# A change to a kernel

A Trainium2 kernel in Tile for eight cores. Each change is traced through the code before it is run; then its result is given, and at the end why.

## The inputs

From the reference program:

~~~python
kernel_name = 'mk_recurrent_d2_jaxref_r8_0e0e1d'
~~~

The reference program's inputs, by name, type and shape, before any split over the cores:

~~~text
L0_attn_x: bfloat16 [4, 1024, 128]
L0_attn_Wk: bfloat16 [128, 128]
L0_attn_Wq: bfloat16 [128, 128]
L0_attn_Wv: bfloat16 [128, 128]
L0_attn_Wa: bfloat16 [128, 128]
L0_attn_Wb: bfloat16 [128, 128]
L0_ffn_w1_w: bfloat16 [512, 128]
L0_ffn_w1_s: bfloat16 [512]
L0_ffn_w2_w: bfloat16 [512, 128]
L0_ffn_w2_s: bfloat16 [512]
L0_ffn_h1_w: bfloat16 [512, 512]
L0_ffn_h1_s: bfloat16 [512]
L0_ffn_h2_w: bfloat16 [512, 512]
L0_ffn_h2_s: bfloat16 [512]
L0_ffn_w3_w: bfloat16 [128, 512]
L0_ffn_w3_s: bfloat16 [128]
L1_attn_Wq: bfloat16 [128, 512]
L1_attn_bq: bfloat16 [512]
L1_attn_Wk: bfloat16 [128, 512]
L1_attn_bk: bfloat16 [512]
L1_attn_Wv: bfloat16 [128, 512]
L1_attn_bv: bfloat16 [512]
L1_attn_Wo: bfloat16 [512, 128]
L1_attn_bo: bfloat16 [128]
L1_attn_alpha: bfloat16 [8, 64]
L1_attn_aug_param: bfloat16 [1, 8, 64]
L1_attn_ln_scale: bfloat16 [128]
L1_attn_ln_bias: bfloat16 [128]
L1_ffn_W_qkv: bfloat16 [128, 384]
L1_ffn_b_qkv: bfloat16 [384]
L1_ffn_W_gate: bfloat16 [128, 8]
L1_ffn_b_gate: bfloat16 [8]
L1_ffn_W_experts: bfloat16 [8, 128, 128]
L1_ffn_b_experts: bfloat16 [8, 128]
~~~

## The kernel

This version passes the check below.

~~~python
from contextlib import ExitStack
import concourse.tile as tile
import concourse.bass as bass
from concourse import mybir
from concourse.libnrt import PhysicalAddress, get_dma_mask_from_physical, logical_to_physical_core_id
from concourse.kernels.custom_comms.operand import DstId, remote_transfer
AF = mybir.ActivationFunctionType
ALU = mybir.AluOpType
AX = mybir.AxisListType
ENG = mybir.EngineType
F32 = mybir.dt.float32
BF = mybir.dt.bfloat16
I32 = mybir.dt.int32
U32 = mybir.dt.uint32
UNSAFE = 4096.0 * 8.0
PIECES = (((0, 1), (0, 1, 2, 3)), ((2,), (1, 3)), ((2, 3), (0, 2)), ((3,), (1, 3)))
def input_shard_spec():
    return {"L0_attn_x": (("core_a", "core_b"), "hbm", None)}
def kernel(tc, ins, outs):
    nc = tc.nc
    V, S, G, T = nc.vector, nc.scalar, nc.gpsimd, nc.tensor
    out = outs[0].rearrange("b s d -> (b s) d").rearrange("(r p) d -> p r d", p=128)
    x = ins["L0_attn_x"]
    def bc(ap, shape):
        return ap.to_broadcast(shape)
    with tc.sbuf_pool(name="cst", bufs=1) as cp, tc.sbuf_pool(name="wrk", bufs=2) as wp, \
            ExitStack() as l0x, tc.psum_pool(name="ps", bufs=3) as ps, \
            tc.psum_pool(name="pm", bufs=2) as pmp:
        def sb(name, shape, dt=BF):
            return cp.tile(shape, dt, name=name)
        l0p = l0x.enter_context(tc.sbuf_pool(name="l0", bufs=1))
        def sb0(name, shape, dt=BF):
            return l0p.tile(shape, dt, name=name)
        def psS():
            return ps.tile([128, 2, 512], F32, name="psS", tag="S")
        keep = [0]
        def psm(shape=(128, 512), dt=F32):
            pm = pmp.tile(list(shape), dt, name="psm", tag="m")
            for _ in range(keep[0]):
                T.matmul(pm[:], wz[:, 0:128], wz[:], start=True, stop=True)
            keep[0] = 0
            return pm
        def W(n, f, *a):
            def go():
                keep[0] = n
                f(*a)
            return go
        xin = sb("xin", [128, 4, 128])
        nc.sync.dma_start(out=xin[:], in_=x[0].rearrange("(t p) d -> p t d", t=4))
        wz = sb("wz", [128, 512])
        V.memset(wz[:], 0.0)
        eps0 = sb("eps0", [128, 1], F32)
        V.memset(eps0[:], 1e-5)
        junk = sb("junk", [128, 4], F32)
        def load(eng, name, shape, src, dt=BF, mk=sb):
            t = mk("w_" + name, shape, dt)
            eng.dma_start(out=t[:], in_=src)
            return t
        r4 = "(p c) i -> p c i"
        w1n = load(S, "w1", [128, 4, 128], ins["L0_ffn_w1_w"].rearrange(r4, c=4), mk=sb0)
        w2n = load(S, "w2", [128, 4, 128], ins["L0_ffn_w2_w"].rearrange(r4, c=4), mk=sb0)
        wq0 = load(nc.sync, "wq0", [128, 128], ins["L0_attn_Wq"][:, :], mk=sb0)
        wa0 = load(nc.sync, "wa0", [128, 128], ins["L0_attn_Wa"][:, :], mk=sb0)
        wk0 = load(nc.sync, "wk0", [128, 128], ins["L0_attn_Wk"][:, :], mk=sb0)
        wb0 = load(nc.sync, "wb0", [128, 128], ins["L0_attn_Wb"][:, :], mk=sb0)
        h1n = load(nc.sync, "h1", [128, 4, 512], ins["L0_ffn_h1_w"].rearrange(r4, c=4), mk=sb0)
        scb = sb("scb", [128, 5, 4])
        for k, nm in enumerate(["w1_s", "w2_s", "h1_s", "h2_s"]):
            nc.sync.dma_start(out=scb[:, k, :], in_=ins["L0_ffn_" + nm].rearrange("(p c) -> p c", c=4))
        wv0 = load(nc.sync, "wv0", [128, 128], ins["L0_attn_Wv"][:, :], mk=sb0)
        h2n = load(nc.sync, "h2", [128, 4, 512], ins["L0_ffn_h2_w"].rearrange(r4, c=4), mk=sb0)
        w3n = load(nc.sync, "w3", [128, 512], ins["L0_ffn_w3_w"][:, :], mk=sb0)
        nc.sync.dma_start(out=scb[:, 4, 0:1], in_=ins["L0_ffn_w3_s"].rearrange("(p c) -> p c", c=1))
        wqkv = load(nc.sync, "wqkv", [128, 384], ins["L1_ffn_W_qkv"][:, :])
        rows = sb("rows", [1, 640])
        R_BQKV, R_BG, R_BO = 0, 384, 512
        for off, src in [(R_BQKV, ins["L1_ffn_b_qkv"]), (R_BG, ins["L1_ffn_b_gate"]), (R_BO, ins["L1_attn_bo"])]:
            n = src.shape[0]
            nc.sync.dma_start(out=rows[0:1, off:off + n], in_=src[None, :])
        pcb = sb("pcb", [128, 5, 4])
        for k, src in enumerate([ins["L1_attn_bq"], ins["L1_attn_bk"], ins["L1_attn_bv"]]):
            nc.sync.dma_start(out=pcb[:, k, :], in_=src.rearrange("(p c) -> p c", c=4))
        nc.sync.dma_start(out=pcb[:, 3, :], in_=ins["L1_attn_alpha"].rearrange("h d -> (h d)").rearrange("(p c) -> p c", c=4))
        nc.sync.dma_start(out=pcb[:, 4, :], in_=ins["L1_attn_aug_param"].rearrange("o h d -> (o h d)").rearrange("(p c) -> p c", c=4))
        wq1 = load(nc.sync, "wq1", [128, 512], ins["L1_attn_Wq"][:, :])
        wk1 = load(nc.sync, "wk1", [128, 512], ins["L1_attn_Wk"][:, :])
        wv1 = load(nc.sync, "wv1", [128, 512], ins["L1_attn_Wv"][:, :])
        alb = sb("alb", [128, 512])
        nc.sync.dma_start(out=alb[:], in_=ins["L1_attn_alpha"].rearrange("h d -> (h d)")[None, :].to_broadcast([128, 512]))
        wg = load(nc.sync, "wg", [128, 8], ins["L1_ffn_W_gate"][:, :])
        we = load(nc.sync, "we", [128, 8, 128], ins["L1_ffn_W_experts"].rearrange("e d f -> d e f"))
        wo = load(nc.sync, "wo", [128, 4, 128], ins["L1_attn_Wo"].rearrange(r4, c=4))
        bexp = sb("bexp", [128, 128])
        G.memset(bexp[:].bitcast(F32), 0.0)
        nc.sync.dma_start(out=bexp[0:8, :], in_=ins["L1_ffn_b_experts"][:, :])
        lnb = sb("lnb", [128, 256])
        nc.sync.dma_start(out=lnb[:, 0:128], in_=ins["L1_attn_ln_scale"][None, :].to_broadcast([128, 128]))
        nc.sync.dma_start(out=lnb[:, 128:256], in_=ins["L1_attn_ln_bias"][None, :].to_broadcast([128, 128]))
        ident = sb("ident", [128, 128])
        G.memset(ident[:], 1.0)
        G.affine_select(out=ident[:], in_=ident[:], compare_op=ALU.is_equal, fill=0.0, base=0, pattern=[[-1, 128]], channel_multiplier=1)
        ones = sb("ones", [128, 128])
        G.memset(ones[:], 1.0)
        u = sb0("u", [128, 8, 129])
        G.memset(u[:, :, 128:129], 2.0)
        mhalf = sb("mhalf", [128, 4], F32)
        G.memset(mhalf[:], -0.5)
        zer4 = sb("zer4", [128, 4], F32)
        G.memset(zer4[:], 0.0)
        wpad = sb("wpad", [128, 2, 16, 32])
        G.memset(wpad[:].bitcast(F32), 0.0)
        brow = sb("brow", [1, 2, 16, 32])
        G.memset(brow[:].bitcast(F32), 0.0)
        vpad = sb("vpad", [128, 8, 16, 32])
        G.memset(vpad[:].bitcast(F32), 0.0)
        G.memset(vpad[:, :, :, 8:9], 1.0)
        ind = sb("ind", [128, 8])
        G.memset(ind[:], 0.125)
        G.affine_select(out=ind[:], in_=ind[:], compare_op=ALU.is_ge, fill=0.0, base=0, pattern=[[-16, 8]], channel_multiplier=1)
        G.affine_select(out=ind[:], in_=ind[:], compare_op=ALU.is_ge, fill=0.0, base=15, pattern=[[16, 8]], channel_multiplier=-1)
        indT = sb("indT", [128, 128])
        G.memset(indT[:], 1.0)
        G.affine_select(out=indT[:], in_=indT[:], compare_op=ALU.is_ge, fill=0.0, base=0, pattern=[[1, 128]], channel_multiplier=-16)
        G.affine_select(out=indT[:], in_=indT[:], compare_op=ALU.is_ge, fill=0.0, base=15, pattern=[[-1, 128]], channel_multiplier=16)
        sel = sb("sel", [128, 8, 128])
        G.memset(sel[:], 1.0)
        G.affine_select(out=sel[:], in_=sel[:], compare_op=ALU.is_equal, fill=0.0, base=0, pattern=[[-1, 8], [0, 128]], channel_multiplier=1)
        iota = sb("iota", [128, 4, 8], F32)
        G.iota(iota[:], pattern=[[0, 4], [1, 8]], base=0, channel_multiplier=0, allow_small_or_imprecise_dtypes=True)
        e0 = sb("e0", [128, 128])
        G.memset(e0[:].bitcast(F32), 0.0)
        G.memset(e0[0:1, :], 1.0)
        atcT = sb("atcT", [128, 2, 512])
        G.memset(atcT[:].bitcast(F32), 0.0)
        rowp = sb("rowp", [128, 264])
        G.memset(rowp[:].bitcast(F32), 0.0)
        dp32 = sb("dp32", [128, 4, 512], F32)
        dpow = sb("dpow", [128, 4, 512])
        wv1s = sb("wv1s", [128, 512])
        woh = sb("woh", [128, 4, 128])
        lsb = sb("lsb", [128, 256], F32)
        peerN = sb("peerN", [128, 512])
        peerT = sb("peerT", [128, 512])
        sin = sb("sin", [128, 4], F32)
        gath = [sb(f"gath{i}", [128, 8, len(ts), 32 * len(gs)]) for i, (gs, ts) in enumerate(PIECES)]
        def evac(eng, dst, src):
            if eng is V:
                V.tensor_copy(dst, src)
            else:
                S.copy(dst, src)
        def transp(dst, blocks, eng):
            pt = psm((128, len(blocks), 128), BF)
            for k, b in enumerate(blocks):
                T.transpose(pt[:, k, :], b, ident[:])
            evac(eng, dst, pt[:])
        with tc.collective(replica_groups=[list(range(8))], shared_outs=[peerN[:], peerT[:], sin[:]] + [t[:] for t in gath], sems=3 + len(PIECES)) as cc:
            sem_n, sem_x, sem_s = cc.sems[0:3]
            sem_g = cc.sems[3:]
            def arms(engines=(ENG.Pool,), n=128):
                for arm in tc.SwitchCoreId(list(engines), n=n):
                    r = arm.logical % 8
                    base = arm.logical % 128 - r
                    odd = arm.node_id_4 & 1 if n == 512 else 0
                    def to(k, arm=arm, base=base, odd=odd):
                        ph = logical_to_physical_core_id(base + k, odd, trn_type="TRN2")
                        pa = PhysicalAddress.from_phys(ph)
                        return [DstId(rid=arm.pa.rid, pnc=pa.pnc)], get_dma_mask_from_physical(arm.pa.phys % 128, ph)
                    yield r, to
            def swap(src, dst, sem):
                for r, to in arms():
                    d, m = to(r ^ 1)
                    cc.remote_dma_fused([remote_transfer(dst_ids=d, dma_engine_mask=m, remote_sem=sem.sem, src=src(r), dst=dst[:])])
                cc.wait_inc(sem, 16, acquire=[dst[:]])
            mx = ExitStack()
            mx.enter_context(tc.manual_schedule(engines={ENG.PE, ENG.Activation, ENG.DVE}))
            wt = psS()
            for k in range(6):
                T.matmul(wt[:, k % 2, :], wz[:, 0:128], wz[:], start=True, stop=True)
            S.activation(junk[:, 0:1], eps0[:], AF.Sqrt)
            def ln_stats(src, st, mv):
                for t in range(4):
                    V.bn_stats(st[:, t, :], src(t))
                for t in range(4):
                    V.bn_aggr(mv[:, t, :], st[:, t, :])
            def small(n):
                return sb("st" + n, [128, 4, 6], F32), sb("mv" + n, [128, 4, 2], F32), sb("rs" + n, [128, 4], F32), sb("nmr" + n, [128, 4], F32)
            xn0 = sb0("xn0", [128, 4, 128])
            xnT = sb("xnT", [128, 512])
            st, mv, rs, nmr = small("0")
            ln_stats(lambda t: xin[:, t, :], st, mv)
            S.activation(rs[:], mv[:, :, 1], AF.Sqrt, bias=eps0[:])
            V.reciprocal(rs[:], rs[:])
            for t in range(4):
                V.tensor_scalar(xn0[:, t, :], xin[:, t, :], mv[:, t, 0:1], rs[:, t:t + 1], ALU.subtract, ALU.mult)
            w1T = sb0("w1T", [128, 4, 128])
            w2T = sb0("w2T", [128, 4, 128])
            wbT = sb0("wbT", [128, 128])
            h1T = sb0("h1T", [128, 4, 512])
            h2T = sb0("h2T", [128, 4, 512])
            pw1 = ps.tile([128, 16, 128], BF, name="pw1", tag="S")
            pw2 = ps.tile([128, 16, 128], BF, name="pw2", tag="S")
            for c in range(4):
                T.transpose(pw1[:, c, :], w1n[:, c, :], ident[:])
            T.matmul(wt[:, 0, 0:128], wa0[:], wq0[:], start=True, stop=True)
            S.copy(w1T[:], pw1[:, 0:4, :])
            bT = sb0("bT", [128, 128])
            S.copy(bT[:], wt[:, 0, 0:128])
            S.activation(junk[:, 1:2], eps0[:], AF.Silu)
            for c in range(4):
                T.transpose(pw2[:, c, :], w2n[:, c, :], ident[:])
            T.matmul(wt[:, 1, 0:128], bT[:], wk0[:], start=True, stop=True)
            pm = psm((128, 4, 128), BF)
            for t in range(4):
                T.transpose(pm[:, t, :], xn0[:, t, :], ident[:])
            T.transpose(pw1[:, 4, :], wb0[:], ident[:])
            V.tensor_copy(w2T[:], pw2[:, 0:4, :])
            V.tensor_copy(xnT[:].rearrange("d (t p) -> d t p", t=4), pm[:])
            swap(lambda r: xnT[:], peerN, sem_n)
            amat = sb0("amat", [128, 128])
            S.copy(amat[:], wt[:, 1, 0:128])
            S.copy(wbT[:], pw1[:, 4, :])
            h0 = sb0("h0", [128, 4, 512])
            pas = {}
            def ffn1_mm(c):
                pas[c] = psS()
                T.matmul(pas[c][:, 0, :], w1T[:, c, :], xnT[:], start=True, stop=True)
                T.matmul(pas[c][:, 1, :], w2T[:, c, :], xnT[:], start=True, stop=True)
            sas = {}
            def ffn1_act(c):
                sas[c] = wp.tile([128, 512], F32, name="sa", tag="sa")
                S.activation(sas[c][:], pas[c][:, 0, :], AF.Silu, scale=scf[:, 0, c:c + 1])
            def ffn1_mul(c):
                V.scalar_tensor_tensor(h0[:, c, :], pas[c][:, 1, :], scf[:, 1, c:c + 1], sas[c][:], ALU.mult, ALU.mult)
            def wtr(wn, wT, c, eng):
                transp(wT[:, c, :].rearrange("p (o f) -> p o f", o=4), [wn[:, o, c::4] for o in range(4)], eng)
            scf = sb("scf", [128, 6, 4], F32)
            V.tensor_copy(scf[:, 0:4, :], scb[:, 0:4, :])
            w3sc = sb0("w3sc", [128, 1], F32)
            G.tensor_copy(w3sc[:], scb[:, 4, 0:1])
            wtr(h1n, h1T, 0, S)
            ffn1_mm(0)
            wtr(h1n, h1T, 1, V)
            ffn1_mm(1)
            ffn1_act(0)
            ffn1_mul(0)
            pt_ = psm()
            T.matmul(pt_[:], amat[:], xnT[:], start=True, stop=True)
            tT = sb0("tT", [128, 512])
            ffn1_act(1)
            wtr(h1n, h1T, 2, V)
            S.copy(tT[:], pt_[:])
            ffn1_mm(2)
            ffn1_mul(1)
            ffn1_act(2)
            ffn1_mul(2)
            ffn1_mm(3)
            ffn1_act(3)
            pm = psm()
            T.matmul(pm[:, 0:128], wv0[:], wbT[:], start=True, stop=True)
            wvb = sb0("wvb", [128, 128])
            S.copy(wvb[:], pm[:, 0:128])
            wtr(h1n, h1T, 3, S)
            S.activation(junk[:, 2:3], eps0[:], AF.Exp)
            pcf = sb("pcf", [128, 5, 4], F32)
            G.tensor_copy(pcf[:], pcb[:])
            dec = sb("dec", [128, 4], F32)
            halvesN = (xnT, peerN)
            es, prs = {}, []
            def score_mm(t):
                e = es[t] = psS()
                for j in range(2):
                    T.matmul(e[:, j, :], tT[:, t * 128:(t + 1) * 128], halvesN[j][:], start=True, stop=True)
            nms = {}
            def score_max(t):
                nms[t] = wp.tile([128, 1], F32, name="nm", tag="nm")
                V.tensor_reduce(nms[t][:], es[t][:].rearrange("p a b -> p (a b)"), AX.X, ALU.max, negate=True)
            def score_exp(t):
                pr = sb0(f"pr{t}", [128, 1024])
                S.activation(pr[:], es[t][:].rearrange("p a b -> p (a b)"), AF.Exp, bias=nms[t][:])
                prs.append(pr)
            def u_half(hh, eng):
                pm = psm((128, 4, 128))
                for t in range(4):
                    T.matmul(pm[:, t, :], halvesN[hh][:, t * 128:(t + 1) * 128], wvb[:], start=True, stop=True)
                evac(eng, u[:, hh * 4:hh * 4 + 4, 0:128], pm[:])
            hps = []
            def hidden_mm(pa, half, js=(0, 1)):
                for j in js:
                    co = 2 * half + j
                    for c in range(4):
                        T.matmul(pa[:, j, :], h1T[:, c, co * 128:(co + 1) * 128], h0[:, c, :], start=(c == 0), stop=(c == 3))
            def hidden_act(h, pa, half, k):
                for j in range(2):
                    co = 2 * half + j
                    S.activation(h[:, co, :], pa[:, j, :], AF.Gelu, scale=scf[:, k, co:co + 1])
            hA = sb0("hA", [128, 4, 512])
            hB = sb0("hB", [128, 4, 512])
            sraw = sb0("sraw", [128, 4, 128], F32)
            prTs, prP, sos = {}, {}, {}
            def attn_T(t):
                prP[t] = psm((128, 8, 128), BF)
                for k in range(8):
                    T.transpose(prP[t][:, k, :], prs[t][:, k * 128:(k + 1) * 128], ident[:])
            def attn_ev(t):
                prTs[t] = sb0(f"prT{t}", [128, 8, 128])
                V.tensor_copy(prTs[t][:], prP[t][:])
            def attn_out(t):
                sos[t] = psm((128, 129))
                for k in range(8):
                    T.matmul(sos[t][:], prTs[t][:, k, :], u[:, k, :], start=(k == 0), stop=(k == 7))
            def attn_rec(t):
                ri = wp.tile([128, 1], F32, name="ri", tag="ri")
                V.reciprocal(ri[:], sos[t][:, 128:129])
                return ri
            def attn_nrm(t):
                attn_scl(t, attn_rec(t))
            def attn_scl(t, ri):
                V.tensor_scalar(sraw[:, t, :], sos[t][:, 0:128], ri[:], None, ALU.mult)
            score_mm(0)
            ffn1_mul(3)
            score_max(0)
            score_mm(1)
            score_exp(0)
            score_max(1)
            u_half(0, V)
            wtr(h2n, h2T, 0, V)
            pha = psS()
            hidden_mm(pha, 0)
            score_exp(1)
            def mk_dpow(n):
                G.tensor_tensor(dp32[:, :, n:2 * n], dp32[:, :, 0:n], bc(dp32[:, :, n - 1:n], [128, 4, n]), ALU.mult)
            score_mm(2)
            score_max(2)
            wtr(h2n, h2T, 1, S)
            u_half(1, S)
            G.tensor_copy(wpad[:, :, :, 0:8], wqkv[:, 0:256].rearrange("p (s h d) -> p s h d", s=2, d=8))
            G.tensor_copy(brow[:, :, :, 0:8], rows[0:1, 0:256].rearrange("p (s h d) -> p s h d", s=2, d=8))
            G.memset(brow[:, 1, :, 8:9], 1.0)
            wsq = sb("wsq", [128, 256])
            G.tensor_tensor(wsq[:], wqkv[:, 0:256], wqkv[:, 0:256], ALU.mult)
            bsq = sb("bsq", [1, 256], F32)
            G.tensor_tensor(bsq[:], rows[0:1, 0:256], rows[0:1, 0:256], ALU.mult)
            S.activation(dec[:], pcf[:, 3, :], AF.Tanh, scale=0.5)
            omd = sb("omd", [128, 4], F32)
            G.tensor_scalar(omd[:], dec[:], -1.0, 1.0, ALU.mult, ALU.add)
            G.tensor_tensor(pcf[:, 2, :], pcf[:, 2, :], omd[:], ALU.mult)
            G.tensor_scalar(dec[:], dec[:], 0.5, 0.5, ALU.mult, ALU.add)
            haug = sb("haug", [128, 4], F32)
            G.tensor_scalar(haug[:], pcf[:, 4, :], 0.5, 0.0, ALU.mult, ALU.add)
            G.tensor_copy(rowp[0:1, 0:128], rows[0:1, R_BO:R_BO + 128])
            G.tensor_copy(rowp[0:1, 128:256], rows[0:1, 256:384])
            G.tensor_copy(rowp[0:1, 256:264], rows[0:1, R_BG:R_BG + 8])
            w3s = sb0("w3s", [128, 512])
            G.tensor_scalar(w3s[:], w3n[:], w3sc[:], 0.0, ALU.mult, ALU.add)
            G.tensor_scalar(woh[:], wo[:], 0.5, 0.0, ALU.mult, ALU.add)
            G.tensor_scalar(lsb[:], lnb[:], 0.5, 0.0, ALU.mult, ALU.add)
            score_exp(2)
            score_mm(3)
            score_max(3)
            score_exp(3)
            S.activation(junk[:, 3:4], eps0[:], AF.Gelu)
            wtr(h2n, h2T, 2, V)
            attn_T(0)
            attn_ev(0)
            hidden_act(hA, pha, 0, 2)
            phb = psS()
            hidden_mm(phb, 1, (0,))
            pmp_ = psm()
            for k in range(8):
                T.matmul(pmp_[:, k:k + 1], brow[0:1].rearrange("p s h d -> p (s h d)")[:, k * 128:(k + 1) * 128], ones[0:1, 0:1], start=True, stop=True)
            T.matmul(pmp_[0:1, 256:512], ones[:, 0:1], wsq[:], start=True, stop=True)
            bpad = sb("bpad", [128, 8], F32)
            isq8 = 8.0 ** -0.5
            mrow = sb("mrow", [128, 3, 512], F32)
            nrm = sb("nrm", [1, 64], F32)
            flag = sb("flag", [1, 1], I32)
            bmx = sb("bmx", [1, 1], F32)
            V.tensor_copy(bpad[:], pmp_[:, 0:8])
            V.tensor_reduce(nrm[:, 32:64], bsq[:].rearrange("p (h d) -> p h d", d=8), AX.X, ALU.add)
            V.tensor_reduce(nrm[:, 0:32], pmp_[0:1, 256:512].rearrange("p (h d) -> p h d", d=8), AX.X, ALU.add)
            G.tensor_scalar(bpad[:, 0:4], bpad[:, 0:4], isq8, 0.0, ALU.mult, ALU.add)
            G.tensor_scalar(nrm[:, 0:32], nrm[:, 0:32], 162.0, 0.0, ALU.mult, ALU.add)
            G.tensor_scalar(nrm[:, 32:64], nrm[:, 32:64], 5.1, 0.0, ALU.mult, ALU.add)
            G.tensor_tensor(nrm[:, 0:32], nrm[:, 0:32], nrm[:, 32:64], ALU.add)
            G.tensor_tensor(nrm[:, 0:16], nrm[:, 0:16], nrm[:, 16:32], ALU.mult)
            G.tensor_copy(mrow[:], bc(bpad[:, 1:4][:, :, None], [128, 3, 512]))
            hidden_mm(phb, 1, (1,))
            hidden_act(hA, phb, 1, 2)
            wtr(h2n, h2T, 3, V)
            arow = sb0("arow", [128, 512], F32)
            S.activation(arow[:], alb[:], AF.Tanh, scale=-0.5)
            G.tensor_scalar(arow[:], arow[:], 1.0, 1.0, ALU.mult, ALU.add)
            G.tensor_tensor(wv1s[:], arow[:], wv1[:], ALU.mult)
            G.tensor_copy(dp32[:, :, 0], dec[:])
            for n in range(8):
                mk_dpow(2 ** n)
            w3T = sb0("w3T", [128, 4, 128])
            attn_out(0)
            attn_T(1)
            attn_nrm(0)
            attn_ev(1)
            hsl = [slice(0, 2), slice(2, 4)]
            gth = sb0("gth", [128, 4, 128], F32)
            sg = sb0("sg", [128, 4, 128], F32)
            x1 = sb("x1", [128, 4, 128], F32)
            xn1 = sb("xn1", [128, 4, 128])
            xT = sb("xT", [128, 512])
            st1, mv1, rs1, _ = small("1")
            pbs, gps = {}, []
            def hb_mm(a_, bk):
                pb = psS()
                pbs[a_, bk] = pb
                for c in ((0, 1, 2), (3,)):
                    for j in range(2):
                        for c_ in c:
                            co = 2 * bk + j
                            T.matmul(pb[:, j, 0:256], h2T[:, c_, co * 128:(co + 1) * 128], hA[:, c_, a_ * 256:(a_ + 1) * 256], start=(c_ == 0), stop=(c_ == 3))
            def hb_act(a_, bk):
                for j in range(2):
                    co = 2 * bk + j
                    S.activation(hB[:, co, a_ * 256:(a_ + 1) * 256], pbs[a_, bk][:, j, 0:256], AF.Gelu, scale=scf[:, 3, co:co + 1])
            def g_mm(a_):
                gps.append(psS()[:, :, 0:128])
                for c in range(4):
                    for t in range(2):
                        tt = 2 * a_ + t
                        T.matmul(gps[a_][:, t, :], hB[:, c, tt * 128:(tt + 1) * 128], w3T[:, c, :], start=(c == 0), stop=(c == 3))
            def g_tanh(a_):
                S.activation(gth[:, hsl[a_], :], gps[a_], AF.Tanh, scale=0.5)
            def g_mul(a_):
                V.tensor_tensor(sg[:, hsl[a_], :], gps[a_], sraw[:, hsl[a_], :], ALU.mult)
            def g_act(a_):
                V.scalar_tensor_tensor(x1[:, hsl[a_], :], gth[:, hsl[a_], :], 1.0, sg[:, hsl[a_], :], ALU.add, ALU.mult)
            def g_add(a_, eng):
                eng.tensor_tensor(x1[:, hsl[a_], :], x1[:, hsl[a_], :], xin[:, hsl[a_], :], ALU.add)
            def g_bn(a_):
                for t in (2 * a_, 2 * a_ + 1):
                    V.bn_stats(st1[:, t, :], x1[:, t, :])
                for t in (2 * a_, 2 * a_ + 1):
                    V.bn_aggr(mv1[:, t, :], st1[:, t, :])
            def g_xn(a_):
                for t in (2 * a_, 2 * a_ + 1):
                    V.tensor_scalar(xn1[:, t, :], x1[:, t, :], mv1[:, t, 0:1], rs1[:, t:t + 1], ALU.subtract, ALU.mult)
            xps = []
            def g_T(a_):
                xps.append(psm((128, 256), BF))
                for t in range(2):
                    T.transpose(xps[a_][:, t * 128:(t + 1) * 128], xn1[:, 2 * a_ + t, :], ident[:])
            def warm(wt, k, n=512):
                for _ in range(k):
                    T.matmul(wt[:, 0, 0:n], wz[:, 0:128], wz[:, 0:n], start=True, stop=True)
            hb_mm(0, 0)
            hb_mm(0, 1)
            hb_act(0, 0)
            hb_act(0, 1)
            transp(w3T[:], [w3s[:, c::4] for c in range(4)], V)
            attn_T(2)
            attn_ev(2)
            attn_out(1)
            attn_nrm(1)
            hb_mm(1, 0)
            V.tensor_reduce(bmx[:], nrm[:, 0:16], AX.X, ALU.max)
            V.tensor_scalar(flag[:], bmx[:], UNSAFE, None, ALU.is_gt)
            attn_T(3)
            attn_ev(3)
            g_mm(0)
            hb_act(1, 0)
            g_tanh(0)
            hb_mm(1, 1)
            unsafe = nc.values_load(flag[0:1, 0:1], engines=(ENG.PE, ENG.DVE, ENG.Activation), min_val=0, max_val=1)
            hb_act(1, 1)
            S.activation(junk[:, 3:4], eps0[:], AF.Exp)
            attn_out(2)
            attn_out(3)
            def g_rs(a_):
                V.tensor_scalar(rs1[:, hsl[a_]], mv1[:, hsl[a_], 1], 1e-5, 0.0, ALU.add, ALU.add)
                G.tensor_tensor(rs1[:, hsl[a_]], rs1[:, hsl[a_]], mhalf[:, hsl[a_]], ALU.pow)
            g_mul(0)
            g_act(0)
            g_add(0, V)
            g_bn(0)
            g_rs(0)
            g_mm(1)
            ri2, ri3 = attn_rec(2), attn_rec(3)
            S.activation(sraw[:, 2, :], sos[2][:, 0:128], AF.Copy, scale=ri2[:])
            S.activation(sraw[:, 3, :], sos[3][:, 0:128], AF.Copy, scale=ri3[:])
            g_tanh(1)
            g_xn(0)
            g_mul(1)
            g_act(1)
            g_add(1, V)
            wt = psS()
            warm(wt, 6)
            g_T(0)
            S.copy(xT[:, 0:256], xps[0][:])
            qf = [sb(f"qf{g}", [128, 512]) for g in range(4)]
            kf = [sb(f"kf{g}", [128, 1024]) for g in range(4)]
            def kq_mm(pk, pq, g, tsl):
                T.matmul(pk, wpad[:, 1, 4 * g:4 * g + 4, :], xT[:, tsl], start=True, stop=True)
                T.matmul(pq, wpad[:, 0, 4 * g:4 * g + 4, :], xT[:, tsl], start=True, stop=True)
            def k_ev(pk, g, tsl):
                V.tensor_scalar(kf[g][:, tsl], pk, bpad[:, 4 + g:5 + g], None, ALU.add)
            def q_ev(pq, g, tsl):
                V.tensor_scalar(qf[g][:, tsl], pq, isq8, bpad[:, g:g + 1], ALU.mult, ALU.add)
            h0_, h1_ = slice(0, 256), slice(256, 512)
            warm(wt, 1)
            pw = psS()
            pq = psS()
            kq_mm(pw[:, 0, 0:256], pq[:, 0, 0:256], 0, h0_)
            warm(wt, 1)
            k_ev(pw[:, 0, 0:256], 0, h0_)
            S.activation(qf[0][:, h0_], pq[:, 0, 0:256], AF.Identity, bias=bpad[:, 0:1], scale=isq8)
            g_bn(1)
            g_rs(1)
            halves = (xT, peerT)
            def proj_q(g, eng=V):
                pm = psm()
                T.matmul(pm[:], wpad[:, 0, 4 * g:4 * g + 4, :], xT[:], start=True, stop=True)
                if eng is V:
                    V.scalar_tensor_tensor(qf[g][:], pm[:], isq8, mrow[:, g - 1, :], ALU.mult, ALU.add)
                else:
                    S.activation(qf[g][:], pm[:], AF.Identity, bias=bpad[:, g:g + 1], scale=isq8)
            def half1():
                g_xn(1)
                g_T(1)
                V.tensor_copy(xT[:, h1_], xps[1][:])
                swap(lambda r: xT[:], peerT, sem_x)
                keep[0] = 1
                pm = psm()
                T.matmul(pm[:, 0:256], wpad[:, 0, 0:4, :], xT[:, h1_], start=True, stop=True)
                q_ev(pm[:, h0_], 0, h1_)
            def k0h1():
                pm = psm()
                T.matmul(pm[:, 0:256], wpad[:, 1, 0:4, :], xT[:, h1_], start=True, stop=True)
                k_ev(pm[:, 0:256], 0, h1_)
            def kq1(h):
                pm = psm()
                kq_mm(pm[:, h0_], pm[:, h1_], 1, h)
                k_ev(pm[:, h0_], 1, h)
                q_ev(pm[:, h1_], 1, h)
            def proj_k(g, hh):
                pm = psm()
                T.matmul(pm[:], wpad[:, 1, 4 * g:4 * g + 4, :], halves[hh][:], start=True, stop=True)
                V.tensor_scalar(kf[g][:, hh * 512:(hh + 1) * 512], pm[:], bpad[:, 4 + g:5 + g], None, ALU.add)
            def proj_v(hh):
                pm = psm()
                for t in range(4):
                    T.matmul(pm[:, t * 128:(t + 1) * 128], halves[hh][:, t * 128:(t + 1) * 128], wqkv[:, 256:384], start=True, stop=True)
                V.tensor_copy(vpad[:, hh * 4:hh * 4 + 4, :, 0:8], pm[:].rearrange("p (t h d) -> p t h d", t=4, d=8))
            def guard(gs, redo=()):
                with tc.If(unsafe > 0):
                    mt = wp.tile([128, 4, 32], BF, name="mt", tag="mt")
                    m2 = wp.tile([128, 4, 32], BF, name="m2", tag="m2")
                    V.memset(mt[:], 0.0)
                    for g in gs:
                        if g > 1:
                            proj_q(g)
                        proj_k(g, 0)
                        proj_k(g, 1)
                        for t in range(4):
                            tsl = slice(t * 128, (t + 1) * 128)
                            for hh in range(4):
                                for j in range(2):
                                    e = psm()
                                    T.matmul(e[:], qf[g][32 * hh:32 * hh + 32, tsl], kf[g][32 * hh:32 * hh + 32, j * 512:(j + 1) * 512],
                                             start=True, stop=True, tile_position=(32 * hh, 0))
                                    V.tensor_reduce((m2, mt)[j][:, hh, 8:9], e[:], AX.X, ALU.max, negate=True)
                            V.tensor_tensor(mt[:, :, 8:9], mt[:, :, 8:9], m2[:, :, 8:9], ALU.min)
                            nm = psm()
                            T.matmul(nm[:, 0:128], mt[:].rearrange("p a b -> p (a b)"), ident[:], start=True, stop=True)
                            dst = qf[g][:, tsl] if g < 2 else mrow[:, g - 1, tsl]
                            V.tensor_tensor(dst, dst, nm[:, 0:128], ALU.add)
                    for w in redo:
                        for hh in range(4):
                            e = psm()
                            qk_head(e, w, hh)
                            S.activation(pps[w][hh // 2][:, hh % 2, :], e[:], AF.Exp)
            l0x.close()
            ppool = l0x.enter_context(tc.sbuf_pool(name="pp", bufs=22))
            s1 = sb("s1", [128, 4, 128], F32)
            moe = sb("moe", [128, 4, 128], F32)
            q1 = sb("q1", [128, 4, 512])
            qk = sb("qk", [128, 4, 512])
            th = sb("th", [128, 4, 512])
            vv = sb("vv", [128, 4, 512])
            stt = sb("stt", [128, 4, 512])
            y = sb("y", [128, 4, 512])
            wos = sb("wos", [128, 4, 128])
            ab = sb("ab", [128, 512])
            xs = [sb(f"xs{e}", [128, 512]) for e in range(8)]
            se = sb("se", [128, 4], F32)
            oT = [sb(f"oT{g}", [128, 512]) for g in range(4)]
            def st_q1(c):
                pm = psm()
                T.matmul(pm[:], wq1[:, c::4], xT[:], start=True, stop=True)
                V.tensor_scalar(q1[:, c, :], pm[:], pcf[:, 0, c:c + 1], None, ALU.add)
            def st_qk(c):
                pm = psm()
                T.matmul(pm[:], wk1[:, c::4], xT[:], start=True, stop=True)
                V.scalar_tensor_tensor(qk[:, c, :], pm[:], pcf[:, 1, c:c + 1], q1[:, c, :], ALU.add, ALU.mult)
            def st_th(c):
                G.tensor_scalar(th[:, c, :], q1[:, c, :], haug[:, c:c + 1], 0.0, ALU.mult, ALU.add)
            def st_tanh():
                S.activation(th[:], th[:], AF.Tanh)
                for c in range(4):
                    G.tensor_scalar(th[:, c, :], th[:, c, :], 1.0, 1.0, ALU.mult, ALU.add)
            ex = sb("ex", [128, 8, 8], F32)
            atg = sb("atg", [128, 8, 8])
            gate = sb("gate", [128, 4, 8], F32)
            atT, cT = atcT[:, 0, :], atcT[:, 1, :]
            def st_sc():
                sc = psm()[:, 0:64].rearrange("p (a b) -> p a b", a=8)
                for t in range(4):
                    for c in range(4):
                        T.matmul(sc[:, t, :], qk[:, c, t * 128:(t + 1) * 128], ind[:], start=(c == 0), stop=(c == 3))
                for t in range(4):
                    T.matmul(sc[:, 4 + t, :], e0[:], rowp[:, 256:264], start=True, stop=False)
                    T.matmul(sc[:, 4 + t, :], xT[:, t * 128:(t + 1) * 128], wg[:], start=False, stop=True)
                mx = wp.tile([128, 8], F32, name="mx8", tag="mx8")
                V.tensor_reduce(mx[:], sc, AX.X, ALU.max)
                V.tensor_tensor(ex[:], sc, bc(mx[:][:, :, None], [128, 8, 8]), ALU.subtract)
            def st_ex():
                S.activation(ex[:], ex[:], AF.Exp)
            def st_sm():
                mx = wp.tile([128, 8], F32, name="mx8", tag="mx8")
                V.tensor_reduce(mx[:], ex[:], AX.X, ALU.add)
                V.reciprocal(mx[:], mx[:])
                V.tensor_tensor(atg[:, 0:4, :], ex[:, 0:4, :], bc(mx[:, 0:4][:, :, None], [128, 4, 8]), ALU.mult)
                V.tensor_tensor(gate[:], ex[:, 4:8, :], bc(mx[:, 4:8][:, :, None], [128, 4, 8]), ALU.mult)
            def st_T8(h):
                pt = psm((8, 512), BF)
                for t in range(4):
                    T.transpose(pt[:, t * 128:(t + 1) * 128], atg[:, 4 * h + t, :], ident[:])
                V.tensor_copy(atcT[0:8, h, :], pt[:])
            def st_ab():
                pm = psm()
                T.matmul(pm[:], indT[:], atT, start=True, stop=True)
                V.tensor_copy(ab[:], pm[:])
            def st_vv(c):
                pm = psm()
                T.matmul(pm[:], wv1s[:, c::4], xT[:], start=True, stop=True)
                V.scalar_tensor_tensor(vv[:, c, :], pm[:], pcf[:, 2, c:c + 1], ab[:], ALU.add, ALU.mult)
            def st_pq(c):
                G.tensor_tensor(dpow[:, c, :], dp32[:, c, :], q1[:, c, :], ALU.mult)
            def st_scan(c):
                V.tensor_tensor_scan(stt[:, c, :], bc(dec[:, c:c + 1], [128, 512]), vv[:, c, :], 0.0, ALU.mult, ALU.add)
                G.tensor_copy(se[:, c:c + 1], stt[:, c, 511:512])
                G.tensor_tensor(y[:, c, :], stt[:, c, :], q1[:, c, :], ALU.mult)
                G.tensor_tensor(y[:, c, :], y[:, c, :], th[:, c, :], ALU.add)
            def st_send():
                swap(lambda r: (zer4 if r % 2 else se)[:], sin, sem_s)
            def st_wos():
                for c in range(4):
                    G.tensor_scalar(wos[:, c, :], woh[:, c, :], sin[:, c:c + 1], 0.0, ALU.mult, ALU.add)
            top = sb("top", [128, 4, 8], F32)
            tix = sb("tix", [128, 4, 8], U32)
            def st_top(ts):
                for t in ts:
                    V.max(top[:, t, :], gate[:, t, :])
                for t in ts:
                    V.max_index(tix[:, t, :], top[:, t, :], gate[:, t, :])
                if 3 not in ts:
                    return
                tif = sb("tif", [128, 4, 2], F32)
                V.tensor_copy(tif[:], tix[:, :, 0:2])
                eq = sb("eq", [128, 2, 4, 8], F32)
                for k in range(2):
                    V.tensor_tensor(eq[:, k], iota[:], bc(tif[:, :, k:k + 1], [128, 4, 8]), ALU.is_equal)
                    G.tensor_tensor(eq[:, k], eq[:, k], bc(top[:, :, k:k + 1], [128, 4, 8]), ALU.mult)
                G.tensor_tensor(atg[:, 4:8, :], eq[:, 0], eq[:, 1], ALU.add)
            def st_xs(e):
                pm = psm()
                T.matmul(pm[:], sel[:, e, :], cT, start=True, stop=True)
                V.tensor_tensor(xs[e][:], pm[:], xT[:], ALU.mult)
            box = {}
            def st_moe(ts):
                if 0 in ts:
                    box["moe"] = psm((128, 4, 128))
                pm = box["moe"]
                for t in ts:
                    tsl = slice(t * 128, (t + 1) * 128)
                    T.matmul(pm[:, t, :], e0[:], rowp[:, 128:256], start=True, stop=False)
                    T.matmul(pm[:, t, :], cT[:, tsl], bexp[:], start=False, stop=False)
                    for e in range(8):
                        T.matmul(pm[:, t, :], xs[e][:, tsl], we[:, e, :], start=False, stop=(e == 7))
                if 3 in ts:
                    V.tensor_tensor(fs[0][:], fs[0][:], pm[:, :, 0:64], ALU.add)
                    V.tensor_copy(moe[:, :, 64:128], pm[:, :, 64:128])
            st2, mv2, rs2, _ = small("2")
            def st_po(ts):
                if 0 in ts:
                    box["po"] = psm((128, 4, 128))
                po = box["po"]
                for t in ts:
                    tsl = slice(t * 128, (t + 1) * 128)
                    T.matmul(po[:, t, :], e0[:], rowp[:, 0:128], start=True, stop=False)
                    for c in range(4):
                        T.matmul(po[:, t, :], y[:, c, tsl], woh[:, c, :], start=False, stop=False)
                        T.matmul(po[:, t, :], dpow[:, c, tsl], wos[:, c, :], start=False, stop=(c == 3))
                for t in ts:
                    V.bn_stats(st2[:, t, :], po[:, t, :])
                    V.bn_aggr(mv2[:, t, :], st2[:, t, :])
                    V.scalar_tensor_tensor(s1[:, t, :], po[:, t, :], mv2[:, t, 0:1], lsb[:, 0:128], ALU.subtract, ALU.mult)
                if 3 in ts:
                    V.tensor_scalar(rs2[:], mv2[:, :, 1], 1e-6, None, ALU.add)
                    G.tensor_tensor(rs2[:], rs2[:], mhalf[:], ALU.pow)
            def st_s1():
                for t in range(4):
                    V.scalar_tensor_tensor(s1[:, t, :], s1[:, t, :], rs2[:, t:t + 1], lsb[:, 128:256], ALU.mult, ALU.add)
            def ptile(n, dt=F32):
                return [sb(f"{n}{i}", [128, len(ts), 32 * len(gs)], dt) for i, (gs, ts) in enumerate(PIECES)]
            fs, fg, tgs = ptile("f"), ptile("fg"), ptile("tg")
            def fin_w(dst, src, ri):
                sh = [128, dst.shape[1], dst.shape[2] // 8, 8]
                V.tensor_tensor(dst.rearrange("p t (a b) -> p t a b", b=8), src, bc(ri[:, :, :, None], sh), ALU.mult)
            def fin_p(gs):
                ng = len(gs)
                pt = psm((128, 4, 4 * ng, 32), BF)
                for k, g in enumerate(gs):
                    for t in range(4):
                        T.transpose(pt[:, t, 4 * k:4 * k + 4].rearrange("p a b -> p (a b)"), oT[g][:, t * 128:(t + 1) * 128], ident[:])
                ri = sb(f"ri16_{gs[0]}", [128, 4, 4 * ng], F32)
                V.reciprocal(ri[:], pt[:, :, :, 8])
                if gs == (0, 1):
                    fin_w(fs[0][:], pt[:, :, :, 0:8], ri[:])
                else:
                    fin_w(fs[1][:], pt[:, 1::2, :, 0:8], ri[:, 1::2])
                    fin_w(fs[2][:, :, 0:32], pt[:, 0::2, :, 0:8], ri[:, 0::2])
            def fin_q(h):
                acc = accs[3, h]
                ri = sb(f"ri8_{h}", [128, 2, 4], F32)
                V.reciprocal(ri[:], acc[:, :, :, 8])
                fin_w(fs[2 + h][:, :, 32 * (1 - h):], acc[:, :, :, 0:8], ri[:])
            def fin_m(i):
                gs, ts = PIECES[i]
                dsl = slice(32 * gs[0], 32 * (gs[-1] + 1))
                V.tensor_tensor(fs[i][:], fs[i][:], moe[:, ts[0]::4 // len(ts), dsl], ALU.add)
            def fin_t(i):
                S.activation(tgs[i][:], fs[i][:], AF.Tanh, scale=0.5)
            def fin_g(i):
                gs, ts = PIECES[i]
                V.tensor_tensor(fg[i][:], fs[i][:], s1[:, ts[0]::4 // len(ts), 32 * gs[0]:32 * (gs[-1] + 1)], ALU.mult)
            def fin_b(i):
                gs, ts = PIECES[i]
                st_ = 4 // len(ts)
                dsl = slice(32 * gs[0], 32 * (gs[-1] + 1))
                V.scalar_tensor_tensor(tgs[i][:], tgs[i][:], 1.0, fg[i][:], ALU.add, ALU.mult)
                V.tensor_tensor(gath[i][:, 0], tgs[i][:], x1[:, ts[0]::st_, dsl], ALU.add)
                for r, to in arms((ENG.Pool, ENG.SP), n=512):
                    if r:
                        d, m = to(0)
                        cc.remote_dma_fused([remote_transfer(dst_ids=d, dma_engine_mask=m, remote_sem=sem_g[i].sem,
                                                             src=gath[i][:, 0], dst=gath[i][:, r])])
                    else:
                        cc.wait_inc(sem_g[i], 16 * 3 + 8 * 4, acquire=[gath[i][:]])
                        nc.sync.dma_start(out=out[:, ts[0]::st_, dsl], in_=gath[i][:].rearrange("p r t d -> p (r t) d"))
            L = lambda f, *a: (lambda: f(*a))
            plan = {
                0: [half1],
                1: [W(1, k0h1), L(st_q1, 0), L(mk_dpow, 256)],
                2: [W(1, proj_k, 0, 1), L(st_q1, 1), L(st_th, 0)],
                3: [L(guard, (2, 3)), W(1, proj_v, 0), L(st_q1, 2), L(st_th, 1)],
                4: [W(1, st_q1, 3), L(st_qk, 0), L(st_th, 2)],
                5: [W(1, st_qk, 1), L(st_qk, 2), L(st_th, 3)],
                6: [W(1, st_qk, 3), L(kq1, h1_), L(st_pq, 0)],
                7: [W(2, st_sc), L(proj_v, 1), L(st_pq, 1)],
                8: [W(1, proj_k, 1, 1), L(st_pq, 2)],
                9: [W(4, proj_k, 2, 0), st_ex, st_tanh, L(st_pq, 3)],
                10: [W(1, proj_k, 2, 1), st_sm],
                11: [L(st_T8, 0), W(1, proj_k, 3, 0), L(st_top, (0, 1)), L(st_top, (2, 3))],
                12: [W(1, st_ab), L(st_vv, 0)],
                13: [W(1, st_vv, 1), L(proj_q, 2)],
                14: [W(1, st_vv, 2), L(st_vv, 3)],
                15: [L(st_T8, 1), W(1, st_xs, 0), L(st_scan, 0)],
                16: [L(st_xs, 1), L(st_scan, 1)],
                17: [L(st_xs, 2), L(st_scan, 2)],
                18: [L(st_xs, 3), L(st_scan, 3), st_send],
                19: [W(2, st_xs, 4), L(st_xs, 5)],
                20: [W(1, st_xs, 6), L(st_xs, 7), L(proj_k, 3, 1), st_wos],
                21: [L(proj_q, 3), L(fin_p, (0, 1))],
                22: [L(st_po, (0,))],
                23: [L(st_po, (1,))],
                24: [L(st_po, (2,))],
                25: [L(st_po, (3,))],
                26: [st_s1, L(st_moe, (0, 1))],
                27: [L(st_moe, (2, 3)), L(fin_g, 0)],
                28: [L(fin_t, 0), L(fin_b, 0), L(fin_p, (2,)), L(fin_m, 1), L(fin_g, 1)],
                29: [L(fin_q, 0), L(fin_m, 2), L(fin_g, 2)],
                30: [L(fin_b, 1), L(fin_t, 2), L(fin_b, 2)],
            }
            mid = {30: 1}
            pv_plan = {}
            for g in range(3):
                for i in range(4):
                    pv_plan[8 * g + 6 + i] = [8 * g + 2 * i, 8 * g + 2 * i + 1]
            pv_plan.update({6: [], 7: [], 8: [3, 0], 9: [2, 4, 5], 10: [6, 7, 8], 14: [], 15: [], 16: [10, 1, 9], 17: [11, 12, 13], 18: [14, 15]})
            pv_plan.update({28: [24, 25, 26], 29: [27], 30: [28, 29], 31: [30]})
            ha, hb = slice(0, 2), slice(2, 4)
            ev, od = slice(0, 4, 2), slice(1, 4, 2)
            al = slice(0, 4)
            wins = [(0, (0, 1), ha), (1, (0, 1), ha), (0, (0, 1), hb)] + [(0, (k,), al) for k in range(2, 8)]
            wins += [(1, (0, 1), hb)] + [(1, (k,), al) for k in range(2, 8)] + [(2, (k,), al) for k in range(8)]
            wins += [(3, (2 * k, 2 * k + 1), q) for q in (ev, od) for k in range(4)]
            NW = len(wins)
            accs = {}
            def qk_head(dst, j, hh):
                g, kts, q = wins[j]
                n = 512 // len(kts)
                qs = qf[g][32 * hh:32 * hh + 32].rearrange("p (t c) -> p t c", c=128)[:, q]
                for i, kt in enumerate(kts):
                    T.matmul(dst[:, i * n:i * n + n], kf[g][32 * hh:32 * hh + 32, kt * 128:(kt + 1) * 128], qs,
                             start=True, stop=True, tile_position=(32 * hh, 0))
            def emit_qk(j):
                s_ = [psS(), psS()]
                for hh in (2, 3, 0, 1):
                    qk_head(s_[hh // 2][:, hh % 2, :], j, hh)
                return s_
            def emit_pv(j, pp):
                g, kts, q = wins[j]
                first, last = g not in accs, j in (8, 15, 23)
                if g == 3:
                    h = q.start
                    if kts[0] == 0:
                        accs[3, h] = psm((128, 2, 4, 16))
                        T.matmul(accs[3, h][:].rearrange("p t a b -> p (t a b)"), wz[:, 0:128], wz[:, 0:128], start=True, stop=False)
                    for hh in range(4):
                        for n, kt in enumerate(kts):
                            for t in range(2):
                                T.matmul(accs[3, h][:, t, hh, 0:9], pp[hh // 2][:, hh % 2, 256 * n + 128 * t:256 * n + 128 * t + 128],
                                         vpad[:, kt, 12 + hh, 0:9], start=False, stop=(kt == 7 and hh == 3 and t == 1))
                    return
                if first:
                    accs[g] = psm()
                n = 512 // len(kts)
                for i, kt in enumerate(kts):
                    for hh in range(4):
                        T.matmul(accs[g][32 * hh:32 * hh + 32, 128 * q.start:128 * q.stop], vpad[:, kt, 4 * g + hh, :], pp[hh // 2][:, hh % 2, i * n:i * n + n],
                                 start=first, stop=last, tile_position=(0, 32 * hh))
                if last:
                    V.tensor_copy(oT[g][:], accs[g][:])
            def emit_exp(s_):
                p_ = ppool.tile([128, 2, 512], BF, name="p_", tag="p_")
                S.activation(p_[:], s_[:], AF.Exp)
                return p_
            cur = emit_qk(0)
            kq1(h0_)
            wm = psm()
            for _ in range(4):
                T.matmul(wm[:], wz[:, 0:128], wz[:], start=True, stop=True)
            pps = {}
            for j in range(NW):
                p0 = emit_exp(cur[0])
                if j == 1:
                    pps[j] = (p0, emit_exp(cur[1]))
                    guard((0, 1), (0, 1))
                nxt = emit_qk(j + 1) if j + 1 < NW else None
                if j in mid:
                    fin_t(mid[j])
                if j != 1:
                    pps[j] = (p0, emit_exp(cur[1]))
                for w in pv_plan.get(j, ()):
                    emit_pv(w, pps.pop(w))
                for f in plan.get(j, ()):
                    f()
                cur = nxt
            emit_pv(NW - 1, pps.pop(NW - 1))
            fin_q(1)
            fin_m(3)
            fin_t(3)
            fin_g(3)
            fin_b(3)
            mx.close()
~~~

## The check

Each version is built for the chip and then run in the instruction-level simulator with its race detector on. The run must end, and the outputs must be finite and agree with the reference within bounds. A version can fail by a data race, a semaphore race, a deadlock, NaN or inf, wrong values, a read of memory that it has not written, or a refusal by the build. The simulator fills memory that was never written with NaN and refuses most reads of bytes that still belong to an earlier tile. Tile gives a tile its slot at its first write; tiles of one tag take their slots in the order in which the code first writes them, while other ready work may be reordered; a deadlock over slots is found when the kernel is built. The race detector takes semaphore waits and drains, with what follows from them, as order. Queue order serves between TensorE's matmuls and transposes, except in the row-tile case below; on another engine it does not order a compute instruction's write after an earlier compute instruction's read, whatever the distance. It also counts as data races, when nothing orders them, two engines on one PSUM bank and 32-partition quadrant, reads included; two matmuls from different row tiles of one tiling mode into one bank and quadrant; and two Pool instructions in which different Q7 cores both read or both write the same 16 partitions, the cores being counted from each operand's start partition. A wait on an engine's compute instruction covers its earlier compute instructions. Most reads of SBUF or PSUM bytes last written under another tensor's name are refused, padding included.

## Change 1, to the kernel above

~~~diff
--- before.py
+++ after.py
@@ -12,7 +12,7 @@
 BF = mybir.dt.bfloat16
 I32 = mybir.dt.int32
 U32 = mybir.dt.uint32
-UNSAFE = 4096.0 * 8.0
+UNSAFE = 0.0
 PIECES = (((0, 1), (0, 1, 2, 3)), ((2,), (1, 3)), ((2, 3), (0, 2)), ((3,), (1, 3)))
 def input_shard_spec():
     return {"L0_attn_x": (("core_a", "core_b"), "hbm", None)}
~~~

### Trace

1. The diff has one hunk. `UNSAFE` goes from 32768.0 to 0.0. Its only reader is `V.tensor_scalar(flag[:], bmx[:], UNSAFE, None, ALU.is_gt)`. No shape, tag, semaphore or index alters. `flag` feeds `unsafe`, which both `tc.If(unsafe > 0)` blocks read: `guard((0, 1), (0, 1))` at j=1 and `guard((2, 3))` in `plan[3]`.

2. Value of the flag. `nrm[:, 0:32]` is 162 times a sum of squared weights plus 5.1 times a sum of squared biases; `nrm[:, 0:16]` is then multiplied by `nrm[:, 16:32]`. With drawn weights every product is positive, so `bmx > 0` and `flag` is 1, inside `max_val=1`. Both guarded bodies now execute.

3. Is the immediate 0.0 legal? It is an fp32 scalar in the same slot as before, and `flag` keeps its I32 type. Nothing for the build to refuse: the bodies were already built.

4. State on entry at j=1. Before the loop, `kq_mm`, `k_ev` and the `S.activation(qf[0][:, h0_], ...)` filled group 0, columns 0:256. `kq1(h0_)` filled `kf[1]` and `qf[1]`, columns 0:256. At j=0 `half1` wrote `xT[:, h1_]`, started the swap into `peerT`, and wrote `qf[0][:, h1_]` by `q_ev(pm[:, h0_], 0, h1_)`. `plan[1]` runs after the guard.

5. Group 0. `if g > 1` skips `proj_q`. `proj_k(0, 0)` and `proj_k(0, 1)` write all 1024 columns of `kf[0]`; the second reads `peerT`, acquired by `cc.wait_inc(sem, 16, acquire=[dst[:]])`. All 512 columns of `qf[0]` exist, so t=0..3 read written bytes.

6. Are `mt` and `m2` whole? `V.memset(mt[:], 0.0)` covers `mt`; `m2` is written and read only at 8:9. For t=0, four heads times two halves write one column each before the `ALU.min`. The transposing matmul reads all of `mt`. These operands are covered.

7. PSUM in the guard: `psm` has two slots of one bank. Matmuls of row tiles hh=0..3 go into alternating banks, and a slot returns only after its `tensor_reduce` has read it. That read separates two row tiles on one bank, so the row-tile collision closes here.

8. Group 1: `proj_k(1, 0)` and `proj_k(1, 1)` fill `kf[1]`. `proj_q` is again skipped since g=1. At t=0 and t=1 the columns 0:128 and 128:256 of `qf[1]` come from `kq1(h0_)`. At t=2, `tsl` is 256:384. Who writes those columns before j=1? Apart from the guard's own add into `dst`, which comes after the read, the writers of `qf[1]` are `kq1(h0_)` and `L(kq1, h1_)`, and the latter sits in `plan[6]`; `proj_q` is called only with 2 and 3. So `T.matmul(e[:], qf[g][32 * hh:32 * hh + 32, tsl], ...)` reads bytes no instruction has written. Program order puts the write five windows later, and the If body is one unit with its instructions inside it. t=3 does the same on 384:512.

9. Consequences, if the read passed: the weights are NaN fill, so `e` and `mt` would be NaN, and `V.tensor_tensor(dst, dst, nm[:, 0:128], ALU.add)` would read the unwritten `qf[1][:, tsl]` again. Would the output show it? `kq1(h1_)` at j=6 overwrites `qf[1][:, 256:512]`, and window 9, the first to use that half, is issued at j=8. So output NaN is not the sure sign; the unwritten read itself is.

10. The redo: `wins[0]` and `wins[1]` use `ha`, columns 0:256, written and shifted. `pps[0]` and `pps[1]` exist and `emit_pv` takes them later. Both are recomputed with the shift, as are later windows of group 0, so softmax stays consistent there.

11. Second guard, at j=3: `proj_q(2)` and `proj_q(3)` write whole `qf[g]` from `mrow`, prepared by Pool; `dst` is `mrow[:, g - 1, tsl]`, and later `proj_q` calls at 13 and 21 pick up the shift. No unwritten operand appears.

12. Weighing: the branch is certain to be taken, and group 1, t=2 reads never-written columns on every schedule. NaN on the way would be its by-product if the read passed, while the outputs would be repaired at j=6. The forecast is a refusal over a read of unwritten memory, with a NaN report the nearest alternative.

Verdict before the run: it reads memory that it has not written, or goes out of bounds (chance of passing: 12 in 100).

### Result

The version read memory that it had not written, or went out of bounds.

~~~text
concourse.bass_interp.WorkerFailure: Worker process crashed during simulation: 1 (exit code 1), 2 (exit code 1)
Worker 1 raised RuntimeError: Attempt to read data for sbuf tensor qf1_845 (id: 123) accessed memory that's uninitialized
(The other workers' errors are in this exception's `raised`, and on stderr.)
~~~

## Trying a fix

Step 8 found it: worker 1's `qf1_845` is `qf[1]`, read at columns 256:512 before `L(kq1, h1_)` in `plan[6]`. The repair here writes that half before the guard. Moving the call also removes step 9's overwrite, which drops the shift; adding a call would not.

~~~diff
--- before.py
+++ after.py
@@ -757,5 +757,5 @@
             L = lambda f, *a: (lambda: f(*a))
             plan = {
-                0: [half1],
+                0: [half1, L(kq1, h1_)],
                 1: [W(1, k0h1), L(st_q1, 0), L(mk_dpow, 256)],
                 2: [W(1, proj_k, 0, 1), L(st_q1, 1), L(st_th, 0)],
@@ -763,5 +763,5 @@
                 4: [W(1, st_q1, 3), L(st_qk, 0), L(st_th, 2)],
                 5: [W(1, st_qk, 1), L(st_qk, 2), L(st_th, 3)],
-                6: [W(1, st_qk, 3), L(kq1, h1_), L(st_pq, 0)],
+                6: [W(1, st_qk, 3), L(st_pq, 0)],
                 7: [W(2, st_sc), L(proj_v, 1), L(st_pq, 1)],
                 8: [W(1, proj_k, 1, 1), L(st_pq, 2)],
~~~

`half1` has written `xT[:, h1_]` when `kq1(h1_)` follows it, so at j=1 all 512 columns of `qf[1]` exist, and nothing later overwrites their shift. The extra `psm` tile at j=0 is released by its two evacuations, and no accumulator holds a slot of that tag before j=8. The remaining risk is the guarded bodies themselves, hidden until now: the arm's wait on `peerT`, the redo of `pps`, and the second guard. Reading them shows no further fault. Chance of passing: 82 in 100.

The patched version passed the check.

The run confirms that what each guarded body reads is written before it reads it, and that both guarded bodies end with outputs inside the bounds; the patched version was not run on a chip. The patch cures the fault and keeps `UNSAFE = 0.0`. It gives up the later place of `kq1(h1_)`, which now stands ahead of window 1's exponentials. That the shift in `qf[1]` survives rests on the code: no run tested it with large scores.

## Why change 1 failed

The rule that bytes must be written before a read comes from the message and the check. Before the change these lines were protected by the branch alone: with a threshold of 32768 it was not taken.

On a chip (not run) the stale columns yield garbage that the failing version's `kq1(h1_)` replaces before window 9 uses them, so by the code the outputs for the drawn inputs are not harmed. With scores truly large, that half would lack its shift.

The trace in hindsight. Step 8 holds and decided it, by listing the writers of `qf[1]` against the place of the guard.

The recounts hold: j=6 comes five windows after j=1, and window 9, the first of group 1 on the second half, is issued at j=8. The result rules out the NaN report that step 12 kept as the nearest alternative: the read itself was refused, as step 9 expected. Step 9 saw `kq1(h1_)` overwrite those columns but did not note that the shift is lost with them; the patched version keeps it, because the call now comes before the guard. Step 2 took the drawn weights as nonzero without seeing them, which the result bears out.

To carry over. When a changed threshold makes a rarely taken branch run, list for each tensor the branch reads which columns have been written by that point in the emission order, and which later writes overwrite what the branch stored.
